# A change to a kernel

A Trainium2 kernel in raw Bass. Each change is traced through the code before it is run; then its result is given, and at the end why.

## The inputs

The reference program's inputs, by name, type and shape:

~~~text
x: float32 [8, 112, 1024]
ctx_4096: float32 [8, 375, 1024]
L0_attn_W_in: float32 [4096, 1024]
L0_attn_conv_w: float32 [2048, 4]
L0_attn_conv_b: float32 [2048]
L0_attn_W_x: float32 [96, 2048]
L0_attn_W_dt: float32 [2048, 64]
L0_attn_b_dt: float32 [2048]
L0_attn_A_log: float32 [2048, 16]
L0_attn_D: float32 [2048]
L0_attn_W_out: float32 [1024, 2048]
L0_ffn_router_weight: float32 [64, 1024]
L0_ffn_router_bias: float32 [64]
L0_ffn_expert_bias: float32 [64, 1024]
~~~

## The kernel

This version passes the check below. Parts that the changes do not touch are left out, as marked.

~~~python
import concourse.bass as bass
from concourse import mybir
from contextlib import ExitStack
F32 = mybir.dt.float32
F32R = mybir.dt.float32r
ALU = mybir.AluOpType
ACT = mybir.ActivationFunctionType
AX = mybir.AxisListType
B, L, H = 8, 112, 1024
DI, NS, R, KC = 2048, 16, 64, 4
SK = 375
E = 64
P = 128
G, GB = 2, 4
GT = GB * L
NI, NK = DI // P, H // P
NQ, QI = 4, 4
QD = QI * P
SSM = R + 2 * NS
SC = SK // 3
LN_EPS, RMS_EPS = 1e-5, 1e-6
LAG = 2
STEPS = NS * GB
LOG_EXP = "natural_log_exp_and_others"
def misc_uses():
    order = []
    for g in range(G):
        order += [("ssm", g), ("ssm_tokens", g), ("ssm_back", g)]
        for dq in range(NQ):
            if dq == 0:
                order += [("dt", g, 0, i) for i in range(QI)]
            else:
                order += [("y", g, dq - 1, i) for i in range(QI)]
            if dq < NQ - 1:
                order += [("dt", g, dq + 1, i) for i in range(QI)]
        order += [("y", g, NQ - 1, i) for i in range(QI)]
    return {what: n for n, what in enumerate(order)}
MISC = misc_uses()
def acc_before(it, j):
    if it == 0 and j == 0:
        return None
    return (it - 1, 7) if j == 0 else (it, j - 1)
def weight_use(it, j):
    return 2 * (it // NQ + 1) + 8 * it + j
def tail_uses():
    order = []
    for g in range(G):
        for what, parts in (("out", 2), ("xT1", 2), ("scores", 1), ("eT", 1), ("pv", 2), ("xT2", 2), ("logits", 1),
                            ("wT", 1), ("mix", 2)):
            order += [(what, b, k) for b in range(GB * g, GB * (g + 1)) for k in range(parts)]
    return order
TAIL = tail_uses()
TAIL_AT = {what: n for n, what in enumerate(TAIL)}
def decoder_layer(nc, x, ctx, ctx_t, w_in, w_out, w_x, w_dt, conv_w, conv_b, b_dt, a_log, d_skip,
                  w_router, b_router, e_bias, out):
    c_rows = nc.dram_tensor("c_rows", (G, NS, GT), F32, kind="Internal").ap()
    with ExitStack() as stack:
        def sb(name, shape, dtype=F32):
            return stack.enter_context(nc.sbuf_tensor(name, shape, dtype))
        def bank(name):
            return stack.enter_context(nc.psum_tensor(name, [P, 512], F32))
        def sem(name):
            return stack.enter_context(nc.semaphore(name))
        xs = sb("xs", [P, G, NI, GT])
# ... lines 65 to 68 left out
        gate = sb("gate", [P, QI, GT])
        tmp = sb("tmp", [P, GB * QD])
        h = sb("h", [P, 4, QI, L])
        wr = sb("wr", [P, 2, NK * P])
        wdt = sb("wdt", [R, 2, QD])
        ident = sb("ident", [P, P])
        ident_r = sb("ident_r", [SSM, SSM], F32R)
        ssm_t = sb("ssm_t", [SSM, GT])
        bc_hi = sb("bc_hi", [SSM, GT], F32R)
        bc_lo = sb("bc_lo", [SSM, GT], F32R)
        nrm = sb("nrm", [L, G, GB, SSM])
# ... lines 80 to 82 left out
        cw = sb("cw", [P, NI, KC])
        cb = sb("cb", [P, NI])
        bdt = sb("bdt", [P, NI])
        dsk = sb("dsk", [P, NI])
# ... lines 87 to 98 left out
        tok = h_flat[0:L, 0:GB * SSM].rearrange("p (b d) -> p b d", b=GB)
        tok_sq = h_flat[0:L, GB * SSM:2 * GB * SSM].rearrange("p (b d) -> p b d", b=GB)
        y_t = tmp[0:L, :].rearrange("p (b d) -> p b d", b=GB)
        lin = tmp[:, 0:QI * GT].rearrange("p (i t) -> p i t", i=QI)
# ... lines 103 to 115 left out
        rT = [ssm_t[0:E, s * L:(s + 1) * L] for s in range(GB)]
        Y = [bank(f"y{b}") for b in range(GB)]
        BB = bank("b")
        DB = bank("drive")
        ACC = bank("acc")
        MB = bank("misc")
        TB = Y + [ACC, MB]
        OB = [BB, DB]
        const_in = sem("const_in")
        ident_ok = sem("ident_ok")
        ident_r_ok = sem("ident_r_ok")
# ... lines 127 to 137 left out
        xf_full = sem("xf_full")
        conv_started = sem("conv_started")
        conv_chain = sem("conv_chain")
        x_silu = sem("x_silu")
        w_in_sem = [sem(f"w_in{s}") for s in range(2)]
        w_used = sem("w_used")
        wdt_in = [sem(f"wdt_in{s}") for s in range(2)]
        misc_full = sem("misc_full")
        ssm_chain = sem("ssm_chain")
        ssm_rows = sem("ssm_rows")
# ... lines 148 to 155 left out
        abs_done = sem("abs_done")
        lin_done = sem("lin_done")
        soft_exp = sem("soft_exp")
        soft_done = sem("soft_done")
        dt_ready = sem("dt_ready")
        u_ready = sem("u_ready")
        zero_cols = sem("zero_cols")
        decay_ready = sem("decay_ready")
        b_full = sem("b_full")
        drive_done = sem("drive_done")
        scan_done = sem("scan_done")
# ... lines 167 to 171 left out
        y_skip = sem("y_skip")
# ... lines 173 to 196 left out
        TAIL_READ = {"out": (x1_added, 2), "xT1": (q1_ready, 2), "scores": (e_ready, 1), "eT": (eT_ready, 1),
                     "pv": (x2_added, 2), "xT2": (q2_ready, 2), "logits": (er_ready, 1), "wT": (wT_ready, 1),
                     "mix": (mixed, 2)}
        def misc_read(m):
            what = list(MISC)[m]
            it = NQ * what[1] + what[2] if len(what) > 2 else 0
            return {"ssm": lambda: (ssm_rows, 2 * what[1] + 1), "ssm_tokens": lambda: (ssm_chain, 7 * what[1] + 1),
                    "ssm_back": lambda: (ssm_rows, 2 * what[1] + 2), "dt": lambda: (lin_done, QI * it + what[3] + 1),
                    "y": lambda: (y_skip, QI * it + what[3] + 1)}[what[0]]()
        def acc_read(it, j):
            if j >= 4:
                return gate_raw, QI * it + j - 3
            if it < NQ:
                return conv_chain, 3 * (NI + QI * it + j + 1)
            return o_cols, 2 * (it - NQ) + j // 2 + 1
        def job_source(it, j):
            dq = it % NQ
            if j >= 4:
                return w_in[NI + 4 * dq + j - 4, :, :]
            return w_in[4 * dq + j, :, :] if it < NQ else w_out[4 * dq + j, :, :]
# ... lines 217 to 219 left out
            def load_x(b):
                sp.dma_start(xt0[b % 2], x[b, :, :]).then_inc(x_in[b % 2], 16)
            def load_first(i):
                sp.dma_start(w_first[:, i % 4, :], w_in[i, :, :]).then_inc(wf_in[i % 4], 16)
            def load_weights(n, source):
                if n >= 2:
                    sp.wait_ge(w_used, n - 1)
                sp.dma_start(wr[:, n % 2, 0:source.shape[1]], source).then_inc(w_in_sem[n % 2], 16)
            def load_wdt(it):
                if it >= 2:
                    sp.wait_ge(misc_full, MISC[("dt", (it - 2) // NQ, (it - 2) % NQ, QI - 1)] + 1)
                dq = it % NQ
                sp.dma_start(wdt[:, it % 2, :], w_dt[:, dq * QD:(dq + 1) * QD]).then_inc(wdt_in[it % 2], 16)
# ... lines 233 to 267 left out
            def load_kT(b):
                if b >= 2:
                    sp.wait_ge(tail_full, TAIL_AT[("scores", b - 2, 0)] + 1)
                sp.dma_start(kT[:, b % 2, :, :], ctx_t[b, :, :, :]).then_inc(t_kT[b % 2], 16)
            def load_kv(b):
                if b >= 2:
                    sp.wait_ge(tail_full, TAIL_AT[("pv", b - 2, 1)] + 1)
                sp.dma_start(kv[:, b % 2, :, :], ctx[b, :, :].rearrange("(c p) n -> p c n", p=SC))\
                  .then_inc(t_kv[b % 2], 16)
            def load_rows(b):
                sp.dma_start(xt[b % GB], x[b, :, :]).then_inc(t_x[b % GB], 16)
# ... lines 279 to 314 left out
        def _(pool):
            pool.memset(ident[:, :], 0.0).then_inc(ident_ok, 1)
            pool.memset(ones[:, :], 1.0)
            pool.memset(eps_ln[:, :], LN_EPS).then_inc(ident_ok, 1)
            pool.wait_ge(ident_ok, 2)
            pool.affine_select(out=ident[:, :], in_=ident[:, :], compare_op=ALU.not_equal, fill=1.0, base=0,
                               pattern=[[-1, P]], channel_multiplier=1).then_inc(ident_ok, 1)
            pool.wait_ge(xf_full, NI)
            pool.memset(decay[:, :, :, :, 0:1].rearrange("p s b i t -> p (s b i) t"), 0.0).then_inc(zero_cols, 1)
            def dt_times_x(it):
                g, dq = it // NQ, it % NQ
                pool.wait_ge(dt_ready, it + 1)
                if it >= 2:
                    pool.wait_ge(drive_done, (it - 1) * STEPS)
                pool.tensor_tensor(u[:, it % 2, :, :], dt[:, it % 2, :, :], xs[:, g, QI * dq:QI * (dq + 1), :],
                                   ALU.mult).then_inc(u_ready, 1)
            def y_gate(it, i):
                g, dq = it // NQ, it % NQ
                pool.wait_ge(y_skip, QI * it + i + 1)
                pool.wait_ge(gate_silu, it + 1)
                col = xs[:, g, QI * dq + i, :]
                pool.tensor_tensor(col, col, gate[:, i, :], ALU.mult).then_inc(y_ready, 1)
            for g in range(G):
                dt_times_x(NQ * g)
                for dq in range(NQ):
                    it = NQ * g + dq
                    for n in range(NS):
                        if dq == 0 and n % 4 == 0:
                            pool.wait_ge(c_in[n // 4], 16 * (g + 1))
                        if n == 11 and dq < NQ - 1:
                            dt_times_x(it + 1)
                        for b in range(GB):
                            step = it * STEPS + n * GB + b
                            if b == 2 and dq > 0 and 2 <= n < 2 + QI:
                                y_gate(it - 1, n - 2)
                            pool.wait_ge(scan_done, step + 1)
                            c_n = c_bc[:, n, b * L:(b + 1) * L].unsqueeze(1).to_broadcast([P, QI, L])
                            pool.tensor_tensor(h[:, b, :, :], h[:, b, :, :], c_n, ALU.mult).then_inc(hc_done, 1)
                for i in range(QI):
                    y_gate(NQ * (g + 1) - 1, i)
        @block.scalar
        def _(act):
            def norm_scale(s, count, mv, lv, rs):
                act.wait_ge(mv, count)
                act.activation(stats[:, s, 14:15], stats[:, s, 13:14], ACT.Ln, bias=eps_ln[0:L, :]).then_inc(lv, 1)
                act.wait_ge(lv, count)
                act.activation(stats[:, s, 15:16], stats[:, s, 14:15], ACT.Exp, scale=-0.5).then_inc(rs, 1)
            def conv_start(psum, i, g):
                act.activation(xs[:, g, i, :], psum[:, 0:GT], ACT.Identity,
                               bias=cb[:, i:i + 1], scale=cw[:, i, KC - 1:KC]).then_inc(conv_started, 1)
            def norm_columns(b):
                for half in range(2):
                    act.wait_ge(lnT_full, 2 * b + half + 1)
                    act.copy(xnT[:, 4 * half:4 * half + 4, b * L:(b + 1) * L],
                             Y[2 + half][:, 0:4 * L].rearrange("p (k t) -> p k t", k=4)).then_inc(lnT_used, 1)
# ... lines 370 to 376 left out
            for b in range(GB, B):
# ... lines 378 to 381 left out
                norm_columns(b)
            act.wait_ge(conv_chain, 3 * NI)
            for dq in range(NQ):
                part = xs[:, 0, QI * dq:QI * (dq + 1), :]
                act.activation(part, part, ACT.Silu).then_inc(x_silu, 1)
            act.preload_act_table_set(LOG_EXP)
            def ssm_norm(g):
                act.wait_ge(misc_full, MISC[("ssm", g)] + 1)
                act.copy(ssm_t[:, :], MB[0:SSM, 0:GT]).then_inc(ssm_rows, 1)
                act.wait_ge(ssm_chain, 7 * g + 1)
                act.activation(tok_sq, tok, ACT.Square).then_inc(sq_ready, 1)
                act.wait_ge(ms_ready, g + 1)
                act.activation(ms[:, :, :], ms[:, :, :], ACT.Ln).then_inc(ms_log, 1)
                act.wait_ge(ms_log, g + 1)
                act.activation(ms[:, :, :], ms[:, :, :], ACT.Exp, scale=-0.5).then_inc(rs_ready, 1)
                act.wait_ge(misc_full, MISC[("ssm_back", g)] + 1)
                act.copy(ssm_t[:, :], MB[0:SSM, 0:GT]).then_inc(ssm_rows, 1)
            def soft_start(it, i):
                g, dq = it // NQ, it % NQ
                act.wait_ge(misc_full, MISC[("dt", g, dq, i)] + 1)
                if it >= 2:
                    act.wait_ge(u_ready, it - 1)
                z = bdt[:, QI * dq + i:QI * dq + i + 1]
                act.activation(dt[:, it % 2, i, :], MB[:, 0:GT], ACT.Abs, bias=z).then_inc(abs_done, 1)
                act.activation(lin[:, i, :], MB[:, 0:GT], ACT.Relu, bias=z).then_inc(lin_done, 1)
            def soft_log(it):
                d = dt[:, it % 2, :, :]
                act.wait_ge(abs_done, QI * (it + 1))
                act.activation(d, d, ACT.Exp, scale=-1.0).then_inc(soft_exp, 1)
                act.wait_ge(soft_exp, it + 1)
                act.activation(d, d, ACT.Ln, bias=1.0).then_inc(soft_done, 1)
            def decay_tile(it, n, i):
                state = it * NS + n
                if i == 0:
                    act.wait_ge(dt_ready, it + 1)
                    if state >= 2:
                        act.wait_ge(scan_done, GB * (state - 1))
                tile = QI * (it % NQ) + i
                a = act.activation(decay[:, state % 2, :, i, 1:L],
                                   dt[:, it % 2, i, :].rearrange("p (b t) -> p b t", b=GB)[:, :, 1:L],
                                   ACT.Exp, scale=a_neg[:, tile, n:n + 1])
                if i == QI - 1:
                    a.then_inc(decay_ready, 1)
            def silus(it):
                act.wait_ge(gate_raw, QI * (it + 1))
                act.activation(gate[:, :, :], gate[:, :, :], ACT.Silu).then_inc(gate_silu, 1)
                if it < NQ:
                    act.wait_ge(conv_chain, 3 * (NI + QI * (it + 1)))
                    part = xs[:, 1, QI * it:QI * (it + 1), :]
                    act.activation(part, part, ACT.Silu).then_inc(x_silu, 1)
                act.preload_act_table_set(LOG_EXP)
            def y_rows(it):
                act.wait_ge(dt_ready, it + 1)
                for b in range(GB):
                    act.wait_ge(yT_done, (it + 1) * STEPS - GB + b + 1)
                    act.copy(y_t[:, b, :], Y[b][0:L, :]).then_inc(y_out, 1)
            def projected(it, j):
                if it >= NQ and j in (0, 2):
                    return
                act.wait_ge(w_used, weight_use(it, j) + 1)
                if j >= 4:
                    if it:
                        act.wait_ge(y_ready, QI * it)
                    act.copy(gate[:, j - 4, :], ACC[:, 0:GT]).then_inc(gate_raw, 1)
                elif it < NQ:
                    conv_start(ACC, QI * it + j, 1)
                else:
                    act.copy(xnT[:, 2 * (it - NQ) + j // 2, 0:GT], ACC[:, 0:GT]).then_inc(o_cols, 1)
            for g in range(G):
                ssm_norm(g)
                for i in range(QI):
                    soft_start(NQ * g, i)
                soft_log(NQ * g)
                if g == 0:
                    act.wait_ge(zero_cols, 1)
                    act.wait_ge(a_ready, 1)
                for i in range(QI):
                    decay_tile(NQ * g, 0, i)
                for dq in range(NQ):
                    it = NQ * g + dq
                    for n in range(NS):
                        for b in range(GB):
# ... lines 464 to 469 left out
                            if b == 1 and n == 0 and dq:
                                y_rows(it - 1)
                            if b == 2 and dq < NQ - 1:
                                if 5 <= n < 5 + QI:
                                    soft_start(it + 1, n - 5)
                                if n == 9:
                                    soft_log(it + 1)
                        if n == 0 and dq > 0:
                            silus(it - 1)
# ... lines 479 to 481 left out
            def out_columns(ho):
                act.wait_ge(w_used, weight_use(2 * NQ - 1, 7) + 1 + 2 * (ho + 1))
                act.copy(xnT[:, ho, GT:2 * GT], OB[ho % 2][:, 0:GT]).then_inc(o_cols, 1)
            def columns(what, b, ready):
                for half in range(2):
                    n = TAIL_AT[(what, b, half)]
                    act.wait_ge(tail_full, n + 1)
                    act.copy(q_b[b % GB][:, 4 * half:4 * half + 4, :],
                             TB[n % 6][:, 0:4 * L].rearrange("p (k t) -> p k t", k=4)).then_inc(ready, 1)
# ... lines 491 to 529 left out
        def _(pe):
            def transpose(o, i, last=True, start=True):
                k = i.shape[0]
                return pe.matmul(o, lhsT=i, rhs=ident[0:k, 0:k], start=start, stop=last, is_transpose=True)
            def norm_turn(b):
                pe.wait_ge(xn_ready, b + 1)
                if b:
                    pe.wait_ge(lnT_used, 2 * b)
                for half in range(2):
                    for k in range(4):
                        last = transpose(Y[2 + half][:, k * L:(k + 1) * L],
                                         xn0[b % 2][:, (4 * half + k) * P:(4 * half + k + 1) * P])
                    last.then_inc(lnT_full, 1)
# ... lines 543 to 554 left out
                    last.then_inc(xf_full, 1)
                norm_turn(b)
            pe.wait_ge(lnT_used, 2 * B)
            def misc(what):
                if MISC[what]:
                    pe.wait_ge(*misc_read(MISC[what] - 1))
            def ssm_steps(g):
                misc(("ssm", g))
                first = weight_use(NQ * g, 0) - 2
                for i in range(NI):
                    n = first + i // 8
                    if i % 8 == 0:
                        pe.wait_ge(w_in_sem[n % 2], 16 * (n // 2 + 1))
                    if i % QI == 0:
                        pe.wait_ge(x_silu, NQ * g + i // QI + 1)
                    last = pe.matmul(MB[0:SSM, 0:GT], lhsT=wr[:, n % 2, (i % 8) * SSM:(i % 8 + 1) * SSM],
                                     rhs=xs[:, g, i, :], start=(i == 0), stop=(i == NI - 1))
                    if i == 7:
                        last.then_inc(w_used, 1)
                last.then_inc(misc_full, 1)
                pe.wait_ge(misc_full, MISC[("ssm", g)] + 1)
                pe.sem_inc(w_used, 1)
                misc(("ssm_tokens", g))
                for b in range(GB):
                    last = transpose(MB[0:L, b * SSM:(b + 1) * SSM], ssm_t[:, b * L:(b + 1) * L])
                last.then_inc(misc_full, 1)
                misc(("ssm_back", g))
                pe.wait_ge(nrm_ready, g + 1)
                for b in range(GB):
                    last = transpose(MB[0:SSM, b * L:(b + 1) * L], nrm[:, g, b, :])
                last.then_inc(misc_full, 1)
            def dt_tile(it, i):
                misc(("dt", it // NQ, it % NQ, i))
                pe.wait_ge(wdt_in[it % 2], 16 * (it // 2 + 1))
                pe.matmul(MB[:, 0:GT], lhsT=wdt[:, it % 2, i * P:(i + 1) * P], rhs=ssm_t[0:R, :],
                          start=True, stop=True).then_inc(misc_full, 1)
            def y_tile(it, i):
                misc(("y", it // NQ, it % NQ, i))
                pe.wait_ge(y_out, GB * (it + 1))
                for b in range(GB):
                    last = transpose(MB[:, b * L:(b + 1) * L], y_t[:, b, i * P:(i + 1) * P])
                last.then_inc(misc_full, 1)
            def b_all(it, n):
                step = it * STEPS + n * GB
                if step:
                    pe.wait_ge(drive_done, step)
                one_row = ident_r[:, R + n:R + n + 1].to_broadcast([SSM, P])
                pe.matmul(BB[:, 0:GT], lhsT=one_row, rhs=bc_hi[:, :], start=True, stop=False)
                pe.matmul(BB[:, 0:GT], lhsT=one_row, rhs=bc_lo[:, :], start=False, stop=True).then_inc(b_full, 1)
            def sum_states(step):
                it, n, b = step // STEPS, step % STEPS // GB, step % GB
                pe.wait_ge(hc_done, step + 1)
                if n == 0 and it:
                    pe.wait_ge(y_out, GB * (it - 1) + b + 1)
                for i in range(QI):
                    last = transpose(Y[b][0:L, i * P:(i + 1) * P], h[:, b, i, :],
                                     last=(n == NS - 1 and i == QI - 1), start=(n == 0 and i == 0))
                last.then_inc(yT_done, 1)
            def projection(it, j, k):
                g = it // NQ
                n = weight_use(it, j)
                opens = not (g and j in (1, 3))
                if k == 0:
                    pe.wait_ge(w_in_sem[n % 2], 16 * (n // 2 + 1))
                    if opens and acc_before(it, j):
                        pe.wait_ge(*acc_read(*acc_before(it, j)))
                if j >= 4 or g == 0:
                    rhs = xnT[:, k, GT:2 * GT] if g or j < 4 else xnT[:, k, 0:GT]
                else:
                    rhs = xs[:, 0, 8 * (j % 2) + k, :]
                closes = k == NK - 1 and not (g and j in (0, 2))
                last = pe.matmul(ACC[:, 0:GT], lhsT=wr[:, n % 2, k * P:(k + 1) * P], rhs=rhs,
                                 start=(k == 0 and opens), stop=closes)
                if k == NK - 1:
                    last.then_inc(w_used, 1)
            for g in range(G):
                ssm_steps(g)
                for i in range(QI):
                    dt_tile(NQ * g, i)
                pe.wait_ge(bc_ready, 2 * (g + 1))
                b_all(NQ * g, 0)
                if g == 1:
                    pe.wait_ge(y_ready, NQ * QI)
                for dq in range(NQ):
                    it = NQ * g + dq
                    for n in range(NS):
                        for b in range(GB):
                            step = it * STEPS + n * GB + b
                            if step - LAG >= NQ * g * STEPS:
                                sum_states(step - LAG)
                            j, q = n // 2, n % 2 * GB + b
                            if q:
                                projection(it, j, q - 1)
                            if q == 7:
                                projection(it, j, 7)
                            if b == 3 and (n < NS - 1 or dq < NQ - 1):
                                b_all(it + (n + 1) // NS, (n + 1) % NS)
                            if b == 2 and dq > 0 and 1 <= n < 1 + QI:
                                y_tile(it - 1, n - 1)
                            if b == 2 and dq < NQ - 1 and 5 <= n < 5 + QI:
                                dt_tile(it + 1, n - 5)
                for step in range(NQ * (g + 1) * STEPS - LAG, NQ * (g + 1) * STEPS):
                    sum_states(step)
                for i in range(QI):
                    y_tile(NQ * (g + 1) - 1, i)
            def output_tile(ho):
                if ho >= 2:
                    pe.wait_ge(o_cols, NK + ho - 1)
                for hf in range(2):
                    n = weight_use(2 * NQ - 1, 7) + 1 + 2 * ho + hf
                    pe.wait_ge(w_in_sem[n % 2], 16 * (n // 2 + 1))
                    for k in range(8):
                        last = pe.matmul(OB[ho % 2][:, 0:GT], lhsT=wr[:, n % 2, k * P:(k + 1) * P],
                                         rhs=xs[:, 1, 8 * hf + k, :], start=(hf == 0 and k == 0),
                                         stop=(hf == 1 and k == 7))
                    last.then_inc(w_used, 1)
            def tail_bank(what, b, part=0):
                n = TAIL_AT[(what, b, part)]
                if n >= 6:
                    w, bb, k = TAIL[n - 6]
                    read, parts = TAIL_READ[w]
                    pe.wait_ge(read, parts * bb + k + 1)
                return TB[n % 6]
            def turn_rows(what, b, ready):
                pe.wait_ge(ready, b + 1)
                for half in range(2):
                    bank_ = tail_bank(what, b, half)
                    for k in range(4):
                        last = transpose(bank_[:, k * L:(k + 1) * L],
                                         xn[b % GB][:, (4 * half + k) * P:(4 * half + k + 1) * P])
                    last.then_inc(tail_full, 1)
# ... lines 686 to 753 left out
        def _(dve):
            def link(ins, chain, count):
                count[0] += 1
                ins.then_inc(chain, 1)
                dve.wait_ge(chain, count[0])
# ... lines 759 to 761 left out
            def norm_stats(rows, s, ready, chain, count):
                link(dve.bn_stats(stats[:, s, 0:6], rows[:, 0:512]), chain, count)
                link(dve.bn_stats(stats[:, s, 6:12], rows[:, 512:1024]), chain, count)
                dve.bn_aggr(stats[:, s, 12:14], stats[:, s, 0:12]).then_inc(ready, 1)
            def norm_apply(normed, rows, s, count, rs, ready):
                dve.wait_ge(rs, count)
                dve.tensor_scalar(normed, rows, stats[:, s, 12:13], stats[:, s, 15:16],
                                  ALU.subtract, ALU.mult).then_inc(ready, 1)
            def norm_row(b):
                s = b % 2
                dve.wait_ge(x_in[s], 16 * (b // 2 + 1))
                norm_stats(xt0[s], s, mv_ready, ln_chain, ln_count)
                if b >= 2:
                    dve.wait_ge(lnT_full, 2 * (b - 1))
                norm_apply(xn0[s], xt0[s], s, b + 1, rstd_ready, xn_ready)
            def conv(psum, i, g):
                dve.wait_ge(conv_started, NI * g + i + 1)
                col = xs[:, g, i, :].rearrange("p (b t) -> p b t", b=GB)
                raw = psum[:, 0:GT].rearrange("p (b t) -> p b t", b=GB)
                for back in range(1, KC):
                    ins = dve.scalar_tensor_tensor(col[:, :, back:L], raw[:, :, 0:L - back],
                                                   cw[:, i, KC - 1 - back:KC - back], col[:, :, back:L],
                                                   ALU.mult, ALU.add)
                    link(ins, conv_chain, conv_count)
# ... lines 786 to 795 left out
            def ssm_norm(g):
                count = [7 * g]
                dve.wait_ge(misc_full, MISC[("ssm_tokens", g)] + 1)
                link(dve.tensor_copy(tok, MB[0:L, 0:GB * SSM].rearrange("p (b d) -> p b d", b=GB)), ssm_chain, count)
                dve.wait_ge(sq_ready, g + 1)
                parts = ((0, R), (R, R + NS), (R + NS, SSM))
                for k, (a, z) in enumerate(parts):
                    link(dve.reduce_sum(ms[:, k, :], tok_sq[:, :, a:z], AX.X), ssm_chain, count)
                link(dve.tensor_scalar(ms[:, 0, :], ms[:, 0, :], 1.0 / R, RMS_EPS, ALU.mult, ALU.add), ssm_chain, count)
                dve.tensor_scalar(ms[:, 1:3, :], ms[:, 1:3, :], 1.0 / NS, RMS_EPS, ALU.mult, ALU.add)\
                   .then_inc(ms_ready, 1)
                dve.wait_ge(rs_ready, g + 1)
                for k, (a, z) in enumerate(parts):
                    ins = dve.tensor_tensor(nrm[:, g, :, a:z], tok[:, :, a:z],
                                            ms[:, k, :].unsqueeze(2).to_broadcast([L, GB, z - a]), ALU.mult)
                    if k < 2:
                        link(ins, ssm_chain, count)
                ins.then_inc(nrm_ready, 1)
                dve.wait_ge(ssm_rows, 2 * g + 2)
                dve.tensor_copy(bc_hi[:, :], ssm_t[:, :]).then_inc(bc_ready, 1)
                dve.wait_ge(bc_ready, 2 * g + 1)
                dve.tensor_tensor(bc_lo[:, :], ssm_t[:, :], bc_hi[:, :].bitcast(F32), ALU.subtract)\
                   .then_inc(bc_ready, 1)
            def soft_add(it):
                dve.wait_ge(soft_done, it + 1)
                dve.wait_ge(lin_done, QI * (it + 1))
                d = dt[:, it % 2, :, :]
                dve.tensor_tensor(d, d, lin, ALU.add).then_inc(dt_ready, 1)
            def y_tile(it, i):
                g, dq = it // NQ, it % NQ
                tile = QI * dq + i
                col = xs[:, g, tile, :]
                dve.wait_ge(misc_full, MISC[("y", g, dq, i)] + 1)
                dve.scalar_tensor_tensor(col, col, dsk[:, tile:tile + 1], MB[:, 0:GT], ALU.mult, ALU.add)\
                   .then_inc(y_skip, 1)
            def scan_step(it, n, b):
                step = it * STEPS + n * GB + b
                dve.wait_ge(b_full, it * NS + n + 1)
                if step:
                    dve.wait_ge(scan_done, step)
                b_n = BB[:, b * L:(b + 1) * L].unsqueeze(1).to_broadcast([P, QI, L])
                dve.tensor_tensor(DB[:, 0:QI * L].rearrange("p (i t) -> p i t", i=QI),
                                  u[:, it % 2, :, b * L:(b + 1) * L], b_n, ALU.mult).then_inc(drive_done, 1)
                if b == 0:
                    dve.wait_ge(decay_ready, it * NS + n + 1)
                if step >= 4:
                    dve.wait_ge(yT_done, step - 3)
                dve.wait_ge(drive_done, step + 1)
                dve.tensor_tensor_scan(h[:, b, :, :].rearrange("p i t -> p (i t)"),
                                       decay[:, (it * NS + n) % 2, b, :, :].rearrange("p i t -> p (i t)"),
                                       DB[:, 0:QI * L], 0.0, ALU.mult, ALU.add).then_inc(scan_done, 1)
            dve.wait_ge(zero_cols, 1)
            for g in range(G):
                ssm_norm(g)
                soft_add(NQ * g)
                for dq in range(NQ):
                    it = NQ * g + dq
                    dve.wait_ge(u_ready, it + 1)
                    for n in range(NS):
                        for b in range(GB):
                            scan_step(it, n, b)
                            if g == 0 and b == 0 and n in (2, 4, 6, 8):
                                conv(ACC, QI * it + n // 2 - 1, 1)
                            if b == 3 and dq > 0 and 1 <= n < 1 + QI:
                                y_tile(it - 1, n - 1)
                            if b == 3 and dq < NQ - 1 and n == 9:
                                soft_add(it + 1)
                for i in range(QI):
                    y_tile(NQ * (g + 1) - 1, i)
            for g in range(G):
# ... lines 866 to 925 left out
def kernel(**inputs):
# ... lines 927 to 930 left out
    def tiles(w, rows):
        o, i = w.shape
        return w.reshape(o // rows, rows, i // 1024, 8, P).transpose(0, 2, 4, 3, 1).reshape(-1, P, 8 * rows)
    def channels(v):
        return v.reshape(NI, P, -1).transpose(1, 0, 2)
# ... lines 936 to 954 left out
    args = [nc.dram_tensor(k, v.shape, F32, kind="ExternalInput").ap() for k, v in arrays.items()]
    args.append(nc.dram_tensor("out", (B, L, H), F32, kind="ExternalOutput").ap())
# ... lines 957 to 960 left out
~~~

## The check

Each version is built for the chip and then run in the instruction-level simulator with its race detector on. The run must end, and the outputs must be finite and agree with the reference within bounds. A version can fail by a data race, a semaphore race, a deadlock, NaN or inf, wrong values, a read of memory that it has not written, or a refusal by the build. The simulator fills memory that was never written with NaN and refuses most reads of bytes that still belong to an earlier tile.

## Change 1, to the kernel above

~~~diff
--- before.py
+++ after.py
@@ -22,7 +22,7 @@
 LAG = 2
 STEPS = NS * GB
 LOG_EXP = "natural_log_exp_and_others"
-def misc_uses():
+def small_jobs():
     order = []
     for g in range(G):
         order += [("ssm", g), ("ssm_tokens", g), ("ssm_back", g)]
@@ -35,7 +35,24 @@
                 order += [("dt", g, dq + 1, i) for i in range(QI)]
         order += [("y", g, NQ - 1, i) for i in range(QI)]
     return {what: n for n, what in enumerate(order)}
-MISC = misc_uses()
+MISC = small_jobs()
+Y_AT, DT_AT = 1, 5
+def narrow(it, n):
+    dq = it % NQ
+    return (dq > 0 and Y_AT <= n < Y_AT + QI) or (dq < NQ - 1 and DT_AT <= n < DT_AT + QI)
+def drive_bank(it, n, b):
+    return 0 if b >= 2 and narrow(it, n) else b % 2
+def last_in_bank(step):
+    def bank_of(s):
+        return drive_bank(s // STEPS, s % STEPS // GB, s % GB)
+    return next((s for s in range(step - 1, max(step - 5, -1), -1) if bank_of(s) == bank_of(step)), None)
+def job_bank(what):
+    kind, i = what[0], what[-1]
+    if kind == "y" and what[2] == NQ - 1:
+        return i % 2
+    if kind == "dt" and what[2] == 0:
+        return (i + 1) % 2
+    return {"ssm": 0, "ssm_tokens": 1, "ssm_back": 0}.get(kind, 1)
 def acc_before(it, j):
     if it == 0 and j == 0:
         return None
@@ -69,6 +86,7 @@
         gate = sb("gate", [P, QI, GT])
         tmp = sb("tmp", [P, GB * QD])
         h = sb("h", [P, 4, QI, L])
+        raw = sb("raw", [P, GT])
         wr = sb("wr", [P, 2, NK * P])
         wdt = sb("wdt", [R, 2, QD])
         ident = sb("ident", [P, P])
@@ -116,11 +134,10 @@
         rT = [ssm_t[0:E, s * L:(s + 1) * L] for s in range(GB)]
         Y = [bank(f"y{b}") for b in range(GB)]
         BB = bank("b")
-        DB = bank("drive")
+        DB = [bank(f"drive{k}") for k in range(2)]
         ACC = bank("acc")
-        MB = bank("misc")
-        TB = Y + [ACC, MB]
-        OB = [BB, DB]
+        TB = Y + [ACC, DB[1]]
+        OB = [BB, DB[0]]
         const_in = sem("const_in")
         ident_ok = sem("ident_ok")
         ident_r_ok = sem("ident_r_ok")
@@ -138,6 +155,7 @@
         xf_full = sem("xf_full")
         conv_started = sem("conv_started")
         conv_chain = sem("conv_chain")
+        raw_copied = sem("raw_copied")
         x_silu = sem("x_silu")
         w_in_sem = [sem(f"w_in{s}") for s in range(2)]
         w_used = sem("w_used")
@@ -207,7 +225,7 @@
             if j >= 4:
                 return gate_raw, QI * it + j - 3
             if it < NQ:
-                return conv_chain, 3 * (NI + QI * it + j + 1)
+                return raw_copied, QI * it + j + 1
             return o_cols, 2 * (it - NQ) + j // 2 + 1
         def job_source(it, j):
             dq = it % NQ
@@ -321,12 +339,12 @@
                                pattern=[[-1, P]], channel_multiplier=1).then_inc(ident_ok, 1)
             pool.wait_ge(xf_full, NI)
             pool.memset(decay[:, :, :, :, 0:1].rearrange("p s b i t -> p (s b i) t"), 0.0).then_inc(zero_cols, 1)
-            def dt_times_x(it):
+            def dt_times_x(it, i):
                 g, dq = it // NQ, it % NQ
-                pool.wait_ge(dt_ready, it + 1)
+                pool.wait_ge(dt_ready, QI * it + i + 1)
                 if it >= 2:
                     pool.wait_ge(drive_done, (it - 1) * STEPS)
-                pool.tensor_tensor(u[:, it % 2, :, :], dt[:, it % 2, :, :], xs[:, g, QI * dq:QI * (dq + 1), :],
+                pool.tensor_tensor(u[:, it % 2, i, :], dt[:, it % 2, i, :], xs[:, g, QI * dq + i, :],
                                    ALU.mult).then_inc(u_ready, 1)
             def y_gate(it, i):
                 g, dq = it // NQ, it % NQ
@@ -335,18 +353,19 @@
                 col = xs[:, g, QI * dq + i, :]
                 pool.tensor_tensor(col, col, gate[:, i, :], ALU.mult).then_inc(y_ready, 1)
             for g in range(G):
-                dt_times_x(NQ * g)
+                for i in range(QI):
+                    dt_times_x(NQ * g, i)
                 for dq in range(NQ):
                     it = NQ * g + dq
                     for n in range(NS):
                         if dq == 0 and n % 4 == 0:
                             pool.wait_ge(c_in[n // 4], 16 * (g + 1))
-                        if n == 11 and dq < NQ - 1:
-                            dt_times_x(it + 1)
                         for b in range(GB):
                             step = it * STEPS + n * GB + b
                             if b == 2 and dq > 0 and 2 <= n < 2 + QI:
                                 y_gate(it - 1, n - 2)
+                            if b == 2 and dq < NQ - 1 and 11 <= n < 11 + QI:
+                                dt_times_x(it + 1, n - 11)
                             pool.wait_ge(scan_done, step + 1)
                             c_n = c_bc[:, n, b * L:(b + 1) * L].unsqueeze(1).to_broadcast([P, QI, L])
                             pool.tensor_tensor(h[:, b, :, :], h[:, b, :, :], c_n, ALU.mult).then_inc(hc_done, 1)
@@ -387,7 +406,7 @@
             act.preload_act_table_set(LOG_EXP)
             def ssm_norm(g):
                 act.wait_ge(misc_full, MISC[("ssm", g)] + 1)
-                act.copy(ssm_t[:, :], MB[0:SSM, 0:GT]).then_inc(ssm_rows, 1)
+                act.copy(ssm_t[:, :], DB[0][0:SSM, 0:GT]).then_inc(ssm_rows, 1)
                 act.wait_ge(ssm_chain, 7 * g + 1)
                 act.activation(tok_sq, tok, ACT.Square).then_inc(sq_ready, 1)
                 act.wait_ge(ms_ready, g + 1)
@@ -395,25 +414,28 @@
                 act.wait_ge(ms_log, g + 1)
                 act.activation(ms[:, :, :], ms[:, :, :], ACT.Exp, scale=-0.5).then_inc(rs_ready, 1)
                 act.wait_ge(misc_full, MISC[("ssm_back", g)] + 1)
-                act.copy(ssm_t[:, :], MB[0:SSM, 0:GT]).then_inc(ssm_rows, 1)
+                act.copy(ssm_t[:, :], DB[0][0:SSM, 0:GT]).then_inc(ssm_rows, 1)
             def soft_start(it, i):
                 g, dq = it // NQ, it % NQ
-                act.wait_ge(misc_full, MISC[("dt", g, dq, i)] + 1)
+                what = ("dt", g, dq, i)
+                act.wait_ge(misc_full, MISC[what] + 1)
+                act.activation(lin[:, i, :], DB[job_bank(what)][:, 0:GT], ACT.Identity,
+                               bias=bdt[:, QI * dq + i:QI * dq + i + 1]).then_inc(lin_done, 1)
+            def soft_abs(it):
+                act.wait_ge(lin_done, QI * (it + 1))
                 if it >= 2:
-                    act.wait_ge(u_ready, it - 1)
-                z = bdt[:, QI * dq + i:QI * dq + i + 1]
-                act.activation(dt[:, it % 2, i, :], MB[:, 0:GT], ACT.Abs, bias=z).then_inc(abs_done, 1)
-                act.activation(lin[:, i, :], MB[:, 0:GT], ACT.Relu, bias=z).then_inc(lin_done, 1)
+                    act.wait_ge(u_ready, QI * (it - 1))
+                act.activation(dt[:, it % 2, :, :], lin, ACT.Abs).then_inc(abs_done, 1)
             def soft_log(it):
                 d = dt[:, it % 2, :, :]
-                act.wait_ge(abs_done, QI * (it + 1))
+                act.wait_ge(abs_done, it + 1)
                 act.activation(d, d, ACT.Exp, scale=-1.0).then_inc(soft_exp, 1)
                 act.wait_ge(soft_exp, it + 1)
                 act.activation(d, d, ACT.Ln, bias=1.0).then_inc(soft_done, 1)
             def decay_tile(it, n, i):
                 state = it * NS + n
                 if i == 0:
-                    act.wait_ge(dt_ready, it + 1)
+                    act.wait_ge(dt_ready, QI * (it + 1))
                     if state >= 2:
                         act.wait_ge(scan_done, GB * (state - 1))
                 tile = QI * (it % NQ) + i
@@ -431,7 +453,7 @@
                     act.activation(part, part, ACT.Silu).then_inc(x_silu, 1)
                 act.preload_act_table_set(LOG_EXP)
             def y_rows(it):
-                act.wait_ge(dt_ready, it + 1)
+                act.wait_ge(dt_ready, QI * (it + 1))
                 for b in range(GB):
                     act.wait_ge(yT_done, (it + 1) * STEPS - GB + b + 1)
                     act.copy(y_t[:, b, :], Y[b][0:L, :]).then_inc(y_out, 1)
@@ -444,13 +466,18 @@
                         act.wait_ge(y_ready, QI * it)
                     act.copy(gate[:, j - 4, :], ACC[:, 0:GT]).then_inc(gate_raw, 1)
                 elif it < NQ:
-                    conv_start(ACC, QI * it + j, 1)
+                    i = QI * it + j
+                    act.wait_ge(conv_chain, 3 * (NI + i))
+                    act.copy(raw[:, :], ACC[:, 0:GT]).then_inc(raw_copied, 1)
+                    act.wait_ge(raw_copied, i + 1)
+                    conv_start(raw, i, 1)
                 else:
                     act.copy(xnT[:, 2 * (it - NQ) + j // 2, 0:GT], ACC[:, 0:GT]).then_inc(o_cols, 1)
             for g in range(G):
                 ssm_norm(g)
                 for i in range(QI):
                     soft_start(NQ * g, i)
+                soft_abs(NQ * g)
                 soft_log(NQ * g)
                 if g == 0:
                     act.wait_ge(zero_cols, 1)
@@ -470,9 +497,11 @@
                             if b == 1 and n == 0 and dq:
                                 y_rows(it - 1)
                             if b == 2 and dq < NQ - 1:
-                                if 5 <= n < 5 + QI:
-                                    soft_start(it + 1, n - 5)
-                                if n == 9:
+                                if DT_AT <= n < DT_AT + QI:
+                                    soft_start(it + 1, n - DT_AT)
+                                if n == DT_AT + QI - 1:
+                                    soft_abs(it + 1)
+                                if n == DT_AT + QI:
                                     soft_log(it + 1)
                         if n == 0 and dq > 0:
                             silus(it - 1)
@@ -555,11 +584,17 @@
                     last.then_inc(xf_full, 1)
                 norm_turn(b)
             pe.wait_ge(lnT_used, 2 * B)
-            def misc(what):
-                if MISC[what]:
-                    pe.wait_ge(*misc_read(MISC[what] - 1))
+            def small(what, beside=None):
+                m = MISC[what]
+                if beside is not None:
+                    pe.wait_ge(scan_done, beside + 1)
+                elif what[0] == "y" and what[-1] < 2:
+                    pe.wait_ge(scan_done, NQ * (what[1] + 1) * STEPS)
+                elif m >= 2:
+                    pe.wait_ge(*misc_read(m - 2))
+                return DB[job_bank(what)]
             def ssm_steps(g):
-                misc(("ssm", g))
+                bank_ = small(("ssm", g))
                 first = weight_use(NQ * g, 0) - 2
                 for i in range(NI):
                     n = first + i // 8
@@ -567,32 +602,33 @@
                         pe.wait_ge(w_in_sem[n % 2], 16 * (n // 2 + 1))
                     if i % QI == 0:
                         pe.wait_ge(x_silu, NQ * g + i // QI + 1)
-                    last = pe.matmul(MB[0:SSM, 0:GT], lhsT=wr[:, n % 2, (i % 8) * SSM:(i % 8 + 1) * SSM],
+                    last = pe.matmul(bank_[0:SSM, 0:GT], lhsT=wr[:, n % 2, (i % 8) * SSM:(i % 8 + 1) * SSM],
                                      rhs=xs[:, g, i, :], start=(i == 0), stop=(i == NI - 1))
                     if i == 7:
                         last.then_inc(w_used, 1)
                 last.then_inc(misc_full, 1)
                 pe.wait_ge(misc_full, MISC[("ssm", g)] + 1)
                 pe.sem_inc(w_used, 1)
-                misc(("ssm_tokens", g))
+                bank_ = small(("ssm_tokens", g))
+                pe.wait_ge(ssm_rows, 2 * g + 1)
                 for b in range(GB):
-                    last = transpose(MB[0:L, b * SSM:(b + 1) * SSM], ssm_t[:, b * L:(b + 1) * L])
+                    last = transpose(bank_[0:L, b * SSM:(b + 1) * SSM], ssm_t[:, b * L:(b + 1) * L])
                 last.then_inc(misc_full, 1)
-                misc(("ssm_back", g))
+                bank_ = small(("ssm_back", g))
                 pe.wait_ge(nrm_ready, g + 1)
                 for b in range(GB):
-                    last = transpose(MB[0:SSM, b * L:(b + 1) * L], nrm[:, g, b, :])
+                    last = transpose(bank_[0:SSM, b * L:(b + 1) * L], nrm[:, g, b, :])
                 last.then_inc(misc_full, 1)
-            def dt_tile(it, i):
-                misc(("dt", it // NQ, it % NQ, i))
+            def dt_tile(it, i, beside=None):
+                bank_ = small(("dt", it // NQ, it % NQ, i), beside)
                 pe.wait_ge(wdt_in[it % 2], 16 * (it // 2 + 1))
-                pe.matmul(MB[:, 0:GT], lhsT=wdt[:, it % 2, i * P:(i + 1) * P], rhs=ssm_t[0:R, :],
+                pe.matmul(bank_[:, 0:GT], lhsT=wdt[:, it % 2, i * P:(i + 1) * P], rhs=ssm_t[0:R, :],
                           start=True, stop=True).then_inc(misc_full, 1)
-            def y_tile(it, i):
-                misc(("y", it // NQ, it % NQ, i))
+            def y_tile(it, i, beside=None):
+                bank_ = small(("y", it // NQ, it % NQ, i), beside)
                 pe.wait_ge(y_out, GB * (it + 1))
                 for b in range(GB):
-                    last = transpose(MB[:, b * L:(b + 1) * L], y_t[:, b, i * P:(i + 1) * P])
+                    last = transpose(bank_[:, b * L:(b + 1) * L], y_t[:, b, i * P:(i + 1) * P])
                 last.then_inc(misc_full, 1)
             def b_all(it, n):
                 step = it * STEPS + n * GB
@@ -629,6 +665,7 @@
                     last.then_inc(w_used, 1)
             for g in range(G):
                 ssm_steps(g)
+                pe.wait_ge(ssm_rows, 2 * g + 2)
                 for i in range(QI):
                     dt_tile(NQ * g, i)
                 pe.wait_ge(bc_ready, 2 * (g + 1))
@@ -640,6 +677,12 @@
                     for n in range(NS):
                         for b in range(GB):
                             step = it * STEPS + n * GB + b
+                            if b == 3 and (n < NS - 1 or dq < NQ - 1):
+                                b_all(it + (n + 1) // NS, (n + 1) % NS)
+                            if b == 2 and dq > 0 and Y_AT <= n < Y_AT + QI:
+                                y_tile(it - 1, n - Y_AT, step - 1)
+                            if b == 2 and dq < NQ - 1 and DT_AT <= n < DT_AT + QI:
+                                dt_tile(it + 1, n - DT_AT, step - 1)
                             if step - LAG >= NQ * g * STEPS:
                                 sum_states(step - LAG)
                             j, q = n // 2, n % 2 * GB + b
@@ -647,12 +690,6 @@
                                 projection(it, j, q - 1)
                             if q == 7:
                                 projection(it, j, 7)
-                            if b == 3 and (n < NS - 1 or dq < NQ - 1):
-                                b_all(it + (n + 1) // NS, (n + 1) % NS)
-                            if b == 2 and dq > 0 and 1 <= n < 1 + QI:
-                                y_tile(it - 1, n - 1)
-                            if b == 2 and dq < NQ - 1 and 5 <= n < 5 + QI:
-                                dt_tile(it + 1, n - 5)
                 for step in range(NQ * (g + 1) * STEPS - LAG, NQ * (g + 1) * STEPS):
                     sum_states(step)
                 for i in range(QI):
@@ -796,7 +833,7 @@
             def ssm_norm(g):
                 count = [7 * g]
                 dve.wait_ge(misc_full, MISC[("ssm_tokens", g)] + 1)
-                link(dve.tensor_copy(tok, MB[0:L, 0:GB * SSM].rearrange("p (b d) -> p b d", b=GB)), ssm_chain, count)
+                link(dve.tensor_copy(tok, DB[1][0:L, 0:GB * SSM].rearrange("p (b d) -> p b d", b=GB)), ssm_chain, count)
                 dve.wait_ge(sq_ready, g + 1)
                 parts = ((0, R), (R, R + NS), (R + NS, SSM))
                 for k, (a, z) in enumerate(parts):
@@ -816,26 +853,34 @@
                 dve.wait_ge(bc_ready, 2 * g + 1)
                 dve.tensor_tensor(bc_lo[:, :], ssm_t[:, :], bc_hi[:, :].bitcast(F32), ALU.subtract)\
                    .then_inc(bc_ready, 1)
-            def soft_add(it):
+            def soft_add(it, i):
                 dve.wait_ge(soft_done, it + 1)
-                dve.wait_ge(lin_done, QI * (it + 1))
-                d = dt[:, it % 2, :, :]
-                dve.tensor_tensor(d, d, lin, ALU.add).then_inc(dt_ready, 1)
+                d = dt[:, it % 2, i, :]
+                dve.scalar_tensor_tensor(d, lin[:, i, :], 0.0, d, ALU.max, ALU.add).then_inc(dt_ready, 1)
             def y_tile(it, i):
                 g, dq = it // NQ, it % NQ
                 tile = QI * dq + i
                 col = xs[:, g, tile, :]
                 dve.wait_ge(misc_full, MISC[("y", g, dq, i)] + 1)
-                dve.scalar_tensor_tensor(col, col, dsk[:, tile:tile + 1], MB[:, 0:GT], ALU.mult, ALU.add)\
+                dve.scalar_tensor_tensor(col, col, dsk[:, tile:tile + 1], DB[job_bank(("y", g, dq, i))][:, 0:GT], ALU.mult, ALU.add)\
                    .then_inc(y_skip, 1)
-            def scan_step(it, n, b):
+            def drive(it, n, b):
                 step = it * STEPS + n * GB + b
-                dve.wait_ge(b_full, it * NS + n + 1)
-                if step:
-                    dve.wait_ge(scan_done, step)
+                if b == 0:
+                    dve.wait_ge(b_full, it * NS + n + 1)
+                if last_in_bank(step) is not None:
+                    dve.wait_ge(scan_done, last_in_bank(step) + 1)
+                if b == 1 and n and narrow(it, n - 1):
+                    i = n - 1 - DT_AT
+                    if i >= 0:
+                        dve.wait_ge(lin_done, QI * (it + 1) + i + 1)
+                    else:
+                        dve.wait_ge(y_skip, QI * (it - 1) + n - Y_AT)
                 b_n = BB[:, b * L:(b + 1) * L].unsqueeze(1).to_broadcast([P, QI, L])
-                dve.tensor_tensor(DB[:, 0:QI * L].rearrange("p (i t) -> p i t", i=QI),
+                dve.tensor_tensor(DB[drive_bank(it, n, b)][:, 0:QI * L].rearrange("p (i t) -> p i t", i=QI),
                                   u[:, it % 2, :, b * L:(b + 1) * L], b_n, ALU.mult).then_inc(drive_done, 1)
+            def scan(it, n, b):
+                step = it * STEPS + n * GB + b
                 if b == 0:
                     dve.wait_ge(decay_ready, it * NS + n + 1)
                 if step >= 4:
@@ -843,23 +888,49 @@
                 dve.wait_ge(drive_done, step + 1)
                 dve.tensor_tensor_scan(h[:, b, :, :].rearrange("p i t -> p (i t)"),
                                        decay[:, (it * NS + n) % 2, b, :, :].rearrange("p i t -> p (i t)"),
-                                       DB[:, 0:QI * L], 0.0, ALU.mult, ALU.add).then_inc(scan_done, 1)
+                                       DB[drive_bank(it, n, b)][:, 0:QI * L], 0.0, ALU.mult, ALU.add)\
+                   .then_inc(scan_done, 1)
+            def tap(i, back, g=1):
+                if back == 1:
+                    dve.wait_ge(conv_started, NI * g + i + 1)
+                else:
+                    dve.wait_ge(conv_chain, 3 * (NI * g + i) + back - 1)
+                col = xs[:, g, i, :].rearrange("p (b t) -> p b t", b=GB)
+                before = raw[:, :].rearrange("p (b t) -> p b t", b=GB)
+                dve.scalar_tensor_tensor(col[:, :, back:L], before[:, :, 0:L - back],
+                                         cw[:, i, KC - 1 - back:KC - back], col[:, :, back:L],
+                                         ALU.mult, ALU.add).then_inc(conv_chain, 1)
             dve.wait_ge(zero_cols, 1)
             for g in range(G):
                 ssm_norm(g)
-                soft_add(NQ * g)
+                for i in range(QI):
+                    soft_add(NQ * g, i)
                 for dq in range(NQ):
                     it = NQ * g + dq
-                    dve.wait_ge(u_ready, it + 1)
+                    dve.wait_ge(u_ready, QI * (it + 1))
                     for n in range(NS):
-                        for b in range(GB):
-                            scan_step(it, n, b)
-                            if g == 0 and b == 0 and n in (2, 4, 6, 8):
-                                conv(ACC, QI * it + n // 2 - 1, 1)
-                            if b == 3 and dq > 0 and 1 <= n < 1 + QI:
-                                y_tile(it - 1, n - 1)
-                            if b == 3 and dq < NQ - 1 and n == 9:
-                                soft_add(it + 1)
+                        drive(it, n, 0)
+                        drive(it, n, 1)
+                        scan(it, n, 0)
+                        scan(it, n, 1)
+                        if g == 0 and 2 <= n < 10:
+                            tap(QI * it + n // 2 - 1, 3 if n % 2 else 1)
+                        if dq < NQ - 1 and 10 <= n < 10 + QI:
+                            soft_add(it + 1, n - 10)
+                        if narrow(it, n):
+                            drive(it, n, 2)
+                            scan(it, n, 2)
+                            drive(it, n, 3)
+                            if dq > 0 and n < Y_AT + QI:
+                                y_tile(it - 1, n - Y_AT)
+                            scan(it, n, 3)
+                        else:
+                            drive(it, n, 2)
+                            drive(it, n, 3)
+                            scan(it, n, 2)
+                            scan(it, n, 3)
+                        if g == 0 and 2 <= n < 10 and n % 2 == 0:
+                            tap(QI * it + n // 2 - 1, 2)
                 for i in range(QI):
                     y_tile(NQ * (g + 1) - 1, i)
             for g in range(G):
~~~

### Trace

1. Hunks in order.
 - Helpers: `MISC` is built by a renamed function with the same order. New are `narrow`, `drive_bank`, `last_in_bank` and `job_bank`.
 - SBUF gains `raw` [128, 448] F32. PSUM: `MB` goes and `DB` becomes two banks. `TB[5]` becomes `DB[1]`, `OB[1]` becomes `DB[0]`.
 - New semaphore `raw_copied`; `acc_read` uses it for j<4 with it<4.
 - Pool: `dt_times_x` works per i, so `u_ready` and `dt_ready` count 4 per it.
 - ACT: `soft_start` writes only `lin` (Identity), `soft_abs` is new, and `projected` copies `ACC` to `raw` first.
 - PE: `small` replaces `misc`; b_all, y_tile and dt_tile move to the front of each step.
 - DVE: `soft_add` per i; `scan_step` splits into `drive` and `scan`; `tap` replaces `conv` for g=1.

2. Space and names. PSUM holds 4 Y + BB + 2 DB + ACC = 8 banks of 2 KiB, which is all eight. `raw` adds 448·4 = 1792 bytes per partition. Some allocations are left out, so the total cannot be formed. Inside `conv`, `raw = psum...` is a local name and does not disturb the tensor. Any use of `MB` or of `DB` as a tensor in left-out lines cannot be seen.

3. Is the job sequence consistent with `misc_read(m - 2)`? For g=0, m=0,1,2 use banks 0,1,0; dt i=0..3 (m=3..6) use 1,0,1,0. Thus m-2 is the same bank each time: dt0 waits `ssm_chain` 1 (tokens read), dt1 waits `ssm_rows` 2, dt2 waits `lin_done` 1. Final y jobs use i%2; i=0,1 wait `scan_done` 256(g+1), i=2,3 wait `y_skip` of i-2. For g=1, ssm (bank 0) waits for y i=2 (`y_skip` 15) and tokens (bank 1) for y i=3 (16). All match.

4. Dependencies that the old m-1 wait also carried: the tokens transposes read `ssm_t`, now protected by `pe.wait_ge(ssm_rows, 2 * g + 1)`; dt reads the second `ssm_t`, protected by `pe.wait_ge(ssm_rows, 2 * g + 2)`. ssm_back reads `nrm` after `nrm_ready`. ACT rewrites `ssm_t` after `misc_full` of ssm_back, behind the token transposes. Nothing is lost.

5. Jobs beside the scan, it=1. At n=1, banks for b=0..3 are 0,1,0,0. PE at b=2 waits `scan_done` step(b=1)+1, so bank 1 is empty. DVE then touches only bank 0 until its own `y_tile`. The next bank-1 drive is (n=2,b=1), which waits `y_skip` 4·0+2-1 = 1, the y(0,0) read. At n=5, y i=3 was at n=4: i=-1, so the wait is `y_skip` 4. At n=6: i=0, `lin_done` 4·2+0+1 = 9, the read of dt(2,0). At n=9: i=3, `lin_done` 12. For dq=0 only n-1=5..8 is narrow; for dq=3 only 1..4. No job is missed and no bank is shared by two engines.

6. Drive against earlier scans. DVE in-order issue does not order data, so the waits matter. `last_in_bank` looks back four steps. Normal b=2 finds b=0. Narrow b=3 finds b=2, whose scan is already issued. b=1 after a narrow n finds step-4, the farthest needed, and the range includes it. b=0 after narrow finds step-1. Scans issue in order 0,1,2,3, so the counts name the right scan. `scan` waits `drive_done` step+1. The `b_full` wait at b=0 covers b=1..3, as PE rewrites BB only after `drive_done` reaches all four.

7. At the start of g=1, drive(4,0,0) writes bank 0, last read by ACT for dt i=3. DVE has waited `soft_done` 5, which ACT reaches through `soft_exp`, `abs_done` 5 and `lin_done` 20. That orders both banks.

8. Does moving `b_all` ahead of `sum_states` make a cycle? At step s with b=3 it needs drive s. In a narrow n that drive follows scan s-1, which needs `yT_done` s-4, thus sum_states(s-5). PE has already issued sum_states(s-3). Scan s-3 likewise needs only older sums. For y/dt at b=2, PE waits scan (n,1), which needs sum (n-1,1), issued at (n-1,3). No loop appears.

9. Start of an iteration: ACT `y_rows` needs the last sum of it-1, issued at PE (0,1) before that step's projection. PE (0,2) then needs `y_out` for b=0. The y job comes at n=1. Taps: projection j ends at PE (2j+1, 3); `conv_started` is needed by DVE at n=2j+2 after scan(n,1). ACT needs tap 3 of the previous column, which runs at n=2j+1. The ACT placement of `projected` is partly left out. Whether at the end of n=2j+1 or the start of the next n, these waits run forward.

10. `raw` contents: ACT waits `conv_chain` 3(16+i), all taps of i-1, before overwriting; `raw_copied` i+1 orders copy before conv_start. PE reopens ACC after `raw_copied`, with i=4·it+j matching `acc_read`. Tap back=1 waits `conv_started` 16+i+1; back=2 and 3 wait `conv_chain` +1 and +2. Order at n even is 1, then 2; at n odd 3. Values equal the old convolution.

11. Softplus: `lin`=z, dt=|z|, then ln(1+exp(-|z|)), and the fused op gives max(z,0)+dt. This is correct. `scalar_tensor_tensor` has two SBUF tensors and an immediate. `soft_abs` overwrites dt after `u_ready` 4(it-1), covering all four Pool reads of it-2. `lin` and `y_t` share `tmp`: does y_rows(it-1) wait only for `dt_ready` 4·it while soft_add(it) still reads `lin`? ACT already passed decay_tile(it,0,0), which waits 4(it+1). In the other direction soft_start waits `misc_full` of a dt job, later than all y transposes.

12. Pool: soft_add(it+1,i) is at DVE n=10+i and dt_times_x at Pool (11+i, b=2), waiting 4(it+1)+i+1. u is protected by `drive_done` (it'-1)·64. DVE waits `u_ready` 4(it+1) before the first drive. Decay waits for all four adds.

13. Tail: the last bank-1 job is y(7,3), as with `MB`, so the same protection applies to `TB[5]`. All scans finished before y(7,0). `OB[1]`=`DB[0]` is first used at ho=1, after ho=0 consumed every xs tile, hence every y read, provided the left-out lines wait on `y_ready` before those operands.

14. Operands: each changed DVE instruction takes at most one PSUM input, from `BB`, `DB[k]` or the job bank. PSUM writes are F32. Job groups in `DB` are closed before DVE overwrites them, so cleared bits hurt nothing, as the Trainium skill's PSUM page states that only a later accumulating matmul would care.

15. Weighing: no fault was found in the printed lines. The riskiest access is PE writing `DB[1]` in the middle of a state, closed by `pe.wait_ge(scan_done, beside + 1)` before it and the `lin_done`/`y_skip` waits in `drive` after it. What remains open is the left-out ACT placement and space. The forecast is that it passes.

Verdict before the run: it passes the check (chance of passing: 86 in 100).

### Result

The version passed the check.

## Why change 1 passed

A near version failed with a data race:

~~~text
RaceCondition: Single-core race (core 0)
READ(ssm_t) without proper synchronization with prior op WRITE(ssm_t) which is Activation instruction #54, but this READ is only synchronized with Activation instructions through #53.
Prior Instruction I-1695 : ACT TensorCopy wait:S[misc_full]>=1 out=[dt.float32@ssm_t_set:[[448, 96], [1, 448]]] in=[dt.float32@drive0_set:[[512, 96], [1, 448]]]  update:S[ssm_rows]++1
Current Instruction I-3366 :  PE Matmult out=[dt.float32@drive1_set:[[512, 112], [1, 96]]] in=[dt.float32@ident_set:[[128, 96], [1, 96]], dt.float32@ssm_t_set:[[448, 96], [1, 112]]] start_tensor_calc=True stop_tensor_calc=True is_transpose=True tile_size=(128, 128) tile_position=(0, 0) 
~~~

From that version to this one:

~~~diff
--- before.py
+++ after.py
@@ -611,4 +611,5 @@
                 pe.sem_inc(w_used, 1)
                 bank_ = small(("ssm_tokens", g))
+                pe.wait_ge(ssm_rows, 2 * g + 1)
                 for b in range(GB):
                     last = transpose(bank_[0:L, b * SSM:(b + 1) * SSM], ssm_t[:, b * L:(b + 1) * L])
@@ -665,4 +666,5 @@
             for g in range(G):
                 ssm_steps(g)
+                pe.wait_ge(ssm_rows, 2 * g + 2)
                 for i in range(QI):
                     dt_tile(NQ * g, i)
~~~

The easiest break is in `small`. The old `misc` waited on job m-1, and that wait gave two orders: the bank was free, and the previous job's result was in SBUF. `small` waits on m-2, which is right for two alternating banks but drops the second order.

For `("ssm_tokens", 0)`, m is 1, so `small` waits on nothing. ACT's `act.copy(ssm_t[:, :], DB[0][0:SSM, 0:GT])` may still be writing what the transposes read. The near version's message names this pair: the ACT write I-1695, waiting `misc_full>=1`, and the PE transpose I-3366 from `ssm_t_set` into `drive1_set`.

`pe.wait_ge(ssm_rows, 2 * g + 1)` restores that order; formerly `misc_read(0)` gave `ssm_rows` 1. The same loss hits the first `dt_tile`: m-2 is now `ssm_tokens`, giving `ssm_chain`, not the second `ssm_rows` count. `pe.wait_ge(ssm_rows, 2 * g + 2)` covers it. That line missing alone was not run.

The deciding rule, that a cross-engine read needs a wait that proves its producer's write complete, directly or through other engines' waits, fits the message, and the Trainium skill's big-picture page says engines synchronize only through semaphores.

The trace in hindsight. The forecast was right. Step 4 decided it: it asked what the m-1 wait had also carried and closed both `ssm_t` reads with the two `ssm_rows` waits, the lines the near version lacks. The recounted numbers hold, among them `y_skip` 15 and 16, `lin_done` 9 and 12, and `lin_done` 20 at the start of g=1.

Some steps rested on left-out lines: step 2 on total space and stray uses of `MB`, step 9 on where ACT calls `projected`, step 11 on where `decay_tile` runs for later iterations, and step 13 on the tail's `y_ready` wait. The pass settles the build, space and simulated race doubts, but nothing about a chip.

To carry over. When one scratch bank becomes two and the reuse wait moves from job m-1 to m-2, list every SBUF result that the m-1 wait also ordered, and find a separate wait for each, starting with the first jobs, where no wait may remain.
